# A change to a kernel

A Trainium2 kernel in raw Bass. Each change is traced through the code before it is run; then its result is given, and at the end why.

## The inputs

From the reference program:

~~~python
kernel_name = 'mk_recurrent_d2_jaxref_r8_4f5700'
~~~

The reference program's inputs, by name, type and shape:

~~~text
L0_attn_x: float32 [16, 256, 128]
L0_attn_Wq: float32 [128, 512]
L0_attn_Wk: float32 [128, 512]
L0_attn_Wv: float32 [128, 128]
L0_attn_Wg: float32 [128, 128]
L0_attn_Wgk1: float32 [128, 16]
L0_attn_Wgk2: float32 [16, 512]
L0_attn_bgk2: float32 [512]
L0_attn_Wo: float32 [128, 128]
L0_attn_gnw: float32 [32]
L0_ffn_Wg: float32 [8, 128]
L0_ffn_W1: float32 [8, 512, 128]
L0_ffn_b1: float32 [8, 512]
L0_ffn_Wo: float32 [128, 256]
L0_ffn_bo: float32 [128]
L1_attn_w_qkv: float32 [128, 384]
L1_attn_w_proj: float32 [128, 128]
L1_ffn_router_w: float32 [16, 128]
L1_ffn_router_bias: float32 [16]
L1_ffn_bank_mag: float32 [16, 128, 256]
L1_ffn_bank_freq: float32 [16, 128, 256]
L1_ffn_bank_phase: float32 [16, 256]
L1_ffn_bank_down: float32 [16, 256, 128]
L1_ffn_norm_w: float32 [128]
~~~

## The kernel

This version passes the check below. Parts that the changes do not touch are left out, as marked.

~~~python
import concourse.bass as bass
from concourse import mybir
from contextlib import ExitStack
from functools import partial
F32 = mybir.dt.float32
BF16 = mybir.dt.bfloat16
I32 = mybir.dt.int32
ACT = mybir.ActivationFunctionType
ALU = mybir.AluOpType
AX = mybir.AxisListType.X
NT, NB, NG = 32, 16, 8
EXPERTS = (8, 16)
# ... lines 13 to 20 left out
class Sig:
    def __init__(self, sem, per):
        self.sem, self.per = sem, per
    def at(self, unit, step=None):
        return self.sem, unit * self.per + (self.per if step is None else step + 1)
# ... lines 26 to 31 left out
        before, self.until[i] = self.until[i], until
# ... lines 33 to 35 left out
def build(nc, A, out):
    with ExitStack() as ctx:
# ... lines 38 to 57 left out
        xnT = sb(4096)
# ... lines 59 to 174 left out
        n_turned, n_moved = sig("norm_turned"), sig("norm_moved")
# ... lines 176 to 191 left out
        wo_mm, s0_done = sig("wo_mm"), sig("s0_done")
# ... lines 193 to 212 left out
        bank_of = {}
# ... lines 214 to 219 left out
        SQUARE, VARIANCE, SCALE, TURN, MOVE, LOGITS, CHOOSE = range(7)
        lags = ((1, 2, 3, 3, 4, 4, 5), (0, 1, 2, 2, 2, 3, 3))
        def due(l, stage, g):
            h = g - lags[l][stage]
            return h if 0 <= h < NG else None
        def walk(do):
            def mha(a, b):
                for i in range(a, b):
                    if i % 8 < 6:
                        do["mha1"](i // 8, i % 8 // 2, i % 2 * 2)
                    else:
                        do["mha2"](i // 8, i % 2)
            do["setup"]()
            for g in range(NG + 5):
                do["norm"](0, g)
                if g == 4:
                    do["set_gates"]()
            for t in range(-1, 1):
                for part in range(3):
                    do["gla"](t, part)
            do["route"](0)
            for t in range(1, 7):
                do["scatter"](0, t - 1, 6)
                if t == 1:
                    do["set_later"]()
                for part in range(3):
                    do["gla"](t, part)
                for c in range(8 * (t - 1) // 6, 8 * t // 6):
                    do["w1"](c)
            do["ffn0_begin"]()
            for g in range(19):
                for part in range(3):
                    do["ffn0"](g, part)
                    if 7 + g < 20:
                        do["gla"](7 + g, part)
            do["mha_begin"]()
            for g in range(NG + 5):
                do["join"](0, g)
                if g >= 2:
# ... lines 259 to 264 stand in the diff
                mha(36 + 4 * t, 40 + 4 * t)
                do["mf"](t)
            do["mf"](7)
            do["ffn1_begin"]()
            done, left = 64, 80
            for g in range(21):
                do["ffn1"](g, 0)
                do["ffn1"](g, 1)
                n = min(4, -(-left // (21 - g)))
                mha(done, done + (n + 1) // 2)
                do["ffn1"](g, 2)
                mha(done + (n + 1) // 2, done + n)
                done, left = done + n, left - n
            for g in range(NG + 5):
                do["last_join"](g)
            do["end"]()
        block = ctx.enter_context(nc.Block())
        @block.tensor
        def _(eng):
            rings = [Ring(psum[0:4])]
            o_banks, gate_banks = psum[4:6], psum[6:8]
            def bank(key, *until):
                b, before = rings[0].take(*until)
                for w in before:
                    eng.wait_ge(*w)
                bank_of[key] = b
                return b
            mm = partial(eng.matmul, start=True, stop=True, skip_group_check=True)
            def expert_logits(l, g):
                h, E = due(l, LOGITS, g), EXPERTS[l]
                if h is not None:
                    u = 8 * l + h
                    b = bank(("logits", u), l_moved.at(u))
                    eng.wait_ge(*n_moved.at(u))
                    if h == 0:
                        eng.wait_ge(*ld[f"rw{l}"].at(0))
                    for k in range(4):
                        t = 4 * h + k
                        i = mm(b[:, E * k:E * k + E], xnT[:, 128 * t:128 * t + 128], rw[l])
                    i.then_inc(logits.sem, 1)
                    if l == 0:
                        b = bank(("silu", h), silu_done.at(h))
                        if h == 0:
                            eng.wait_ge(*ld["wvg"].at(0))
                        mm(b[:, :], Wvg[:, 128:256], xnT[:, 512 * h:512 * h + 512]).then_inc(silu.sem, 1)
            def normed_turned(l, g):
                h = due(l, TURN, g)
                if h is not None:
                    u = 8 * l + h
                    b = bank(("norm", u), n_moved.at(u))
                    eng.wait_ge(*normed.at(u))
                    if u == 0:
                        eng.wait_ge(*ld["cst"].at(0))
                    for k in range(4):
# ... lines 319 to 329 stand in the diff
                eng.wait_ge(*chosen[l].at(1))
                eng.wait_ge(*set_dve.at(0, 3))
                for n, lhs in enumerate((trib, onesb)):
                    for i in range(2):
                        b = bank(("count", l, n, i), counts.at(l, 2 * n + i))
                        mm(b[:, 0:nh], lhs, O[:, nh * i:nh * i + nh]).then_inc(counted.sem, 1)
                if l == 1:
                    b = bank(("table", l), routed[l].at(0, 20))
                    eng.wait_ge(*routed[l].at(0, 19))
                    eng.wait_ge(*ld["phase"].at(0))
                    for c in range(2):
                        i = mm(b[:, 80 * c:80 * c + 80], phe[0:16, 128 * c:128 * c + 128], RS[l]["oh"][0:16, :])
                    i.then_inc(tabled.sem, 1)
            def gate_in(b):
                k = bank(("gate1", b), gate1_lo.at(b))
                if b == 0:
                    eng.wait_ge(*ld["gk1"].at(0))
                mm(k[0:80, 0:256], Wgk1, xnT[:, 256 * b:256 * b + 256]).then_inc(gate1.sem, 1)
            def gate_out(b):
                G = g1T[b % 2]
                eng.wait_ge(*gate1_lo.at(b))
                if b == 0:
                    eng.wait_ge(*set_dve.at(0, 3))
                for hp, k in enumerate(gate_banks):
                    if b > 0:
                        eng.wait_ge(*decay.at(b - 1, hp))
                    for h in range(2):
                        hh = 2 * hp + h
                        i = mm(k[:, 256 * h:256 * h + 256], Wgk2b[0:82, 128 * hh:128 * hh + 128], G[0:82, :])
                    i.then_inc(gate2.sem, 1)
            def queries_keys(b):
                cols = slice(256 * b, 256 * b + 256)
                for n in range(4):
# ... lines 363 to 365 left out
                    for h in range(2):
                        hh = 2 * (n % 2) + h
                        i = mm(k[:, 256 * h:256 * h + 256], (Wq, Wk)[n // 2][:, 128 * hh:128 * hh + 128], xnT[:, cols])
                    i.then_inc(qk.sem, 1)
            def values(b):
                k = bank(("v", b), v_moved.at(b))
                for u in range(2):
                    i = mm(k[:, 128 * u:128 * u + 128], xnT[:, 256 * b + 128 * u:256 * b + 128 * u + 128], Wvg[:, 0:128])
# ... lines 374 to 426 left out
            def project(b):
                k = bank(("wo", b), s0_done.at(b))
# ... lines 429 to 434 left out
            def gla(t, part):
                def at(b):
                    return 0 <= b < NB
# ... lines 438 to 480 left out
            def expert_up(l, g, j):
# ... lines 482 to 498 left out
                for c in range(4):
                    hi, lo = (Wv[:, z, 128 * c:128 * c + 128] for z in range(2))
                    k = bank_of[(("a", "b"), ("mag", "freq"))[l][c // 2], g, j // 2]
# ... lines 502 to 549 left out
            def queries_keys1(b, half):
                for n in (2 * half, 2 * half + 1):
                    k = bank(("qk1", b, n), m_qk_moved.at(b, n))
                    if n == 0:
                        eng.wait_ge(*n_moved.at(8 + b // 2))
                        if b == 0:
                            eng.wait_ge(*ld["qk"].at(0))
                    for z in range(2):
                        c = 128 * (2 * n + z)
                        j = mm(k[:, 256 * z:256 * z + 256], Wqk[:, c:c + 128], xnT[:, 256 * b:256 * b + 256])
                    j.then_inc(m_qk.sem, 1)
            def values1(b):
# ... lines 562 to 565 left out
                for u in range(2):
                    i = mm(k[:, 128 * u:128 * u + 128], xnT[:, 256 * b + 128 * u:256 * b + 128 * u + 128], Wv)
# ... lines 568 to 643 left out
                    queries_keys1(0, 0)
                    queries_keys1(0, 1)
                if t < NB:
                    s1_pair(t, n, i0)
                if 0 <= t - 1 < NB:
                    s2_pair(t - 1, n, i0)
                if n == 0 and i0 and 0 <= t - 2 < NB:
                    heads_out(t - 2)
                if n == 1 and i0 and 0 <= t - 2 < NB:
                    project1(t - 2)
            def mha2(t, part):
                if part == 0:
                    if t < NB:
                        values1(t)
                    if t + 1 < NB:
                        queries_keys1(t + 1, 0)
                    if t < NB:
                        maxima_turned(t)
                    if 0 <= t - 1 < NB:
                        weigh(t - 1, 0)
                        weigh(t - 1, 1)
                    return
                if t + 1 < NB:
                    queries_keys1(t + 1, 1)
                if 0 <= t - 1 < NB:
                    outputs_turned(t - 1)
            def all_banks():
                r = Ring(psum)
                for i in range(4):
                    r.until[i] = rings[0].until[(rings[0].n + i) % 4]
                r.banks = [rings[0].banks[(rings[0].n + i) % 4] for i in range(4)] + psum[4:8]
                for i in range(2):
                    r.until[4 + i], r.until[6 + i] = (o_y.at(NB - 1, i),), (decay.at(NB - 1, i),)
# ... lines 677 to 683 stand in the diff
        def _(eng):
            loaded = [None]
            def table(name):
                if loaded[0] != name:
                    eng.preload_act_table_set(name)
                    loaded[0] = name
            act = eng.activation
            def norm(l, g):
                h = due(l, SCALE, g)
                if h is not None:
                    u = 8 * l + h
                    k, xo = st[u % (8, 4)[l]], xn[:, 4 * h:4 * h + 4, :]
                    eng.wait_ge(*powed.at(u))
                    for j in range(4):
                        act(xo[:, j], xo[:, j], ACT.Identity, scale=k[:, 8 + j:9 + j]).then_inc(normed.sem, 1)
                h = due(l, SQUARE, g)
                if h is not None:
                    u = 8 * l + h
                    eng.wait_ge(*centred.at(u))
                    if u == 8:
                        eng.wait_ge(*s0_done.at(NB - 1))
# ... lines 705 to 721 stand in the diff
                act(cexp[:, 128 * h:128 * h + 128], cexp[:, 128 * h:128 * h + 128], ACT.Exp).then_inc(chosen_exp.sem, 1)
            def route(l):
                nh = 32 * EXPERTS[l]
                if l == 1:
                    eng.wait_ge(*varied.at(15))
                eng.wait_ge(*chosen[l].at(1))
                for n, dst in enumerate(("cu", "to")):
                    for i in range(2):
                        eng.wait_ge(*counted.at(l, 2 * n + i))
                        act(RS[l][dst][:, nh * i:nh * i + nh], bank_of["count", l, n, i][:, 0:nh], ACT.Copy).then_inc(counts.sem, 1)
                if l == 0:
                    spread(0)
                    spread(1)
                table(EXP_LN)
                eng.wait_ge(*routed[l].at(0, (19, 21)[l]))
                act(RS[l]["q"], RS[l]["q"], ACT.Exp).then_inc(routed_exp.sem, 1)
            def w1(c):
                b = yb0[c % 2]
                eng.wait_ge(ld_w1[c % 2].sem, 16 * (c // 2 + 1))
                act(W1[:, 0, 512 * c:512 * c + 512], b, ACT.Copy).then_inc(w1_hi.sem, 1)
            def mf(c):
                b = rbuf[c % 2]
                eng.wait_ge(ld_mf[c % 2].sem, 16 * (c // 2 + 1))
                act(MF[:, 0, 1024 * c:1024 * c + 1024], b, ACT.Copy).then_inc(mf_hi.sem, 1)
            def gate_moved(b):
                k = bank_of["gate1", b]
                eng.wait_ge(*gate1.at(b))
                if b < 2:
                    eng.wait_ge(*set_pool.at(0, 3))
                else:
                    eng.wait_ge(*gate2.at(b - 2))
                act(g1T[b % 2][0:80, :], k[0:80, 0:256], ACT.Copy).then_inc(gate1_hi.sem, 1)
            def gate_logs(b):
# ... lines 755 to 774 left out
            def keys_moved(b):
                for u in range(2):
# ... lines 777 to 779 left out
                    act(bufKT[b % 2][:, 512 * u:512 * u + 512], bank_of["kt", b, u][:, :], ACT.Copy).then_inc(kt_moved.sem, 1)
            def values_moved(b):
# ... lines 782 to 786 left out
                k = bank_of["v", b][:, 0:256].rearrange("p (u h d) -> p u h d", u=2, h=4)
                for c in range(2):
                    p = slice(64 * c, 64 * c + 64)
                    act(bufV[b % 3][p, :, :, c, :], k[p], ACT.Copy).then_inc(v_moved.sem, 1)
# ... lines 791 to 805 left out
            def attended(b):
                eng.wait_ge(*wo_mm.at(b))
                act(s_all[:, 2 * b:2 * b + 2, :].rearrange("p t d -> p (t d)"), bank_of["wo", b][:, 0:256], ACT.Copy).then_inc(s0_done.sem, 1)
            def gla(t, part):
                def at(b):
                    return 0 <= b < NB
# ... lines 812 to 830 left out
            def hi(l, g):
# ... lines 832 to 836 left out
                act(xTb[g % 2][:, 0, :], bank_of["turn", l, g][:, :], ACT.Copy).then_inc(x_hi[l].sem, 1)
            def gates0(g, p):
# ... lines 839 to 844 left out
                act(thb[p], bank_of["b", g, p][:, :], ACT.Tanh, scale=0.5).then_inc(f0_tanh.sem, 1)
# ... lines 846 to 850 left out
            def hidden1(g, p):
# ... lines 852 to 864 left out
                act(T[:, cs], bank_of["mag", g, p][:, :], ACT.Tanh).then_inc(f1_act.sem, 1)
                act(U[:, cs], bank_of["freq", g, p][:, :], ACT.Abs).then_inc(f1_act.sem, 1)
# ... lines 867 to 889 left out
            def moved1(g):
# ... lines 891 to 893 left out
                act(yb1[g % 2], bank_of["down", 1, g][:, :], ACT.Copy).then_inc(y_out[1].sem, 1)
            def join(l, g):
                if g < NG:
                    Y = cbuf[g].rearrange("p (k t d) -> p k t d", k=2, t=4)
                    w1 = wts[0][0][:, 4 * g:4 * g + 4]
# ... lines 899 to 901 left out
                    for j in range(4):
                        eng.wait_ge(*j_summed.at(g, j))
                        act(Y[:, 1, j], Y[:, 0, j], ACT.Silu, scale=w1[:, j:j + 1]).then_inc(j_tanh.sem, 1)
# ... lines 905 to 919 left out
            def heads_hi(b, half):
                for n in (2 * half, 2 * half + 1):
# ... lines 922 to 928 left out
                    act(hiT[n % 2], bank_of["qk1", b, n][:, :], ACT.Copy).then_inc(m_qk_hi.sem, 1)
            def values_moved1(b):
# ... lines 931 to 935 left out
                act(Ve[b % 2][:, :, :, 0:8], bank_of["v1", b][:, 0:256].rearrange("p (t h c) -> p t h c", t=2, h=16), ACT.Copy).then_inc(m_v_moved.sem, 1)
            def maxima_moved(b):
# ... lines 938 to 940 left out
                act(negT, bank_of["neg", b][:, :].bitcast(BF16)[:, 0:256], ACT.Copy).then_inc(m_neg_moved.sem, 1)
            def exps(b, n, i0):
# ... lines 943 to 945 left out
                for i in (i0, i0 + 1):
# ... lines 947 to 952 left out
                    act(PT[kt_][:, i, gs[0]:gs[0] + len(gs), :], bank_of["s2", b, n, i][:, :].rearrange("p (g q) -> p g q", q=w), ACT.Exp,
                        scale=8 ** -0.5).then_inc(m_exp.sem, 1)
            def weighed_moved(b):
# ... lines 956 to 958 left out
                act(OT[0], bank_of["pv", b, 0][:, :], ACT.Copy).then_inc(m_pv_act.sem, 1)
            def heads_moved(b):
                eng.wait_ge(*m_yt.at(b))
                if b == 0:
                    eng.wait_ge(*m_set.at(0))
                else:
                    eng.wait_ge(*m_proj.at(b - 1))
                act(yT, bank_of["yt", b][:, 0:256], ACT.Copy).then_inc(m_yt_moved.sem, 1)
            def projected(b):
                eng.wait_ge(*m_proj.at(b))
                eng.wait_ge(*joined.at(b // 2))
                act(s_all[:, 2 * b:2 * b + 2, :].rearrange("p t d -> p (t d)"), bank_of["proj", b][:, 0:256], ACT.Copy).then_inc(s1_done.sem, 1)
            def mha1(t, n, i0):
                if t == 0 and n == 0 and i0 == 0:
                    heads_hi(0, 0)
                    heads_hi(0, 1)
                if 0 <= t - 1 < NB:
                    exps(t - 1, n, i0)
                if n == 0 and i0 and 0 <= t - 2 < NB:
                    heads_moved(t - 2)
                if n == 1 and i0 and 0 <= t - 2 < NB:
                    projected(t - 2)
            def mha2(t, part):
                if part == 0:
                    if t < NB:
                        values_moved1(t)
                    if t + 1 < NB:
                        heads_hi(t + 1, 0)
                    if t < NB:
                        maxima_moved(t)
                    if 0 <= t - 1 < NB:
                        weighed_moved(t - 1)
                    return
                if t + 1 < NB:
# ... lines 993 to 999 stand in the diff
        def _(eng):
            tt, ts, stt, cp = eng.tensor_tensor, eng.tensor_scalar, eng.scalar_tensor_tensor, eng.tensor_copy
            red = partial(eng.tensor_reduce, axis=AX)
            def setup():
                eng.wait_ge(*ld["cst"].at(0))
                ts(idt, thr, part, None, ALU.add).then_inc(id_table.sem, 1)
            def set_gates():
                eng.wait_ge(*ld["gk2"].at(0))
                cp(Wgk2b[0:82, :], Wgk2[0:82, :]).then_inc(set_dve.sem, 1)
                for o, i in ((trib, tri), (onesb, ones)):
                    cp(o, i).then_inc(set_dve.sem, 1)
                eng.wait_ge(*set_dve.at(0, 0))
                tt(Wgk2b[64:81, :], Wgk2[64:81, :], Wgk2b[64:81, :], ALU.subtract).then_inc(set_dve.sem, 1)
            def set_later():
                for o, i in ((identb, ident), (negb, negm_c), (negtb, negm_r)):
                    cp(o, i).then_inc(set_dve.sem, 1)
                for g in range(4):
                    ts(selb[:, g, :], ones, picks[:, g:g + 1], None, ALU.mult).then_inc(set_dve.sem, 1)
                eng.wait_ge(*ld["wo"].at(0))
                eng.wait_ge(*ld["gnw"].at(0))
                ts(Wo, Wo, gnw, None, ALU.mult).then_inc(set_dve.sem, 1)
                eng.wait_ge(*ld["b1"].at(0))
                cp(b1r, b1f).then_inc(set_dve.sem, 1)
                for n, c in enumerate(b_part):
                    eng.wait_ge(*set_dve.at(0, 12 + 2 * n))
                    stt(b1f, b1r, c, b1f, ALU.mult, ALU.add).then_inc(set_dve.sem, 1)
                    eng.wait_ge(*set_dve.at(0, 13 + 2 * n))
                    cp(b1r, b1f).then_inc(set_dve.sem, 1)
            def norm(l, g):
                h = due(l, VARIANCE, g)
                if h is not None:
                    u = 8 * l + h
                    va = st[u % (8, 4)[l]][:, 4:8]
                    eng.wait_ge(*squared.at(u))
                    red(va, sqb[l][u % 2].rearrange("p (t d) -> p t d", t=4), op=ALU.add).then_inc(varied.sem, 1)
                    eng.wait_ge(*varied.at(u, 0))
                    ts(va, va, 1.0 / 128, 1e-5, ALU.mult, ALU.add).then_inc(varied.sem, 1)
                if g < NG:
                    u = 8 * l + g
                    mu = st[u % (8, 4)[l]][:, 0:4]
                    xg, xo = x[:, 4 * g:4 * g + 4, :], xn[:, 4 * g:4 * g + 4, :]
                    eng.wait_ge(*(ld_x[g].at(0) if l == 0 else joined.at(u - 8)))
                    if u >= 8:
                        eng.wait_ge(*normed.at(u - 4))
                    red(mu, xg, op=ALU.add).then_inc(centred.sem, 1)
                    eng.wait_ge(*centred.at(u, 0))
                    if u == 8:
                        for i in range(16):
                            eng.wait_ge(*last_scatter(0, i))
                    stt(xo, bc(mu, 2, [128, 4, 128]), -1.0 / 128, xg, ALU.mult, ALU.add).then_inc(centred.sem, 1)
                h = due(l, MOVE, g)
# ... lines 1051 to 1056 stand in the diff
                    L = RS[l]["cu"][:, n * h:n * h + n]
                    eng.wait_ge(*logits.at(u))
                    if u == 8:
                        eng.wait_ge(*s0_done.at(NB - 1))
                        eng.wait_ge(*up[0].at(17))
                        eng.wait_ge(*ld["rb"].at(0))
                    if l == 0:
                        cp(L, bank_of["logits", u][:, 0:n]).then_inc(l_moved.sem, 1)
                    else:
                        sh = [128, 4, E]
                        tt(L.rearrange("p (t e) -> p t e", e=E), bank_of["logits", u][:, 0:n].rearrange("p (t e) -> p t e", e=E), bc(rb, 1, sh),
                           ALU.add).then_inc(l_moved.sem, 1)
                    if h % 4 == 3:
                        choose(l, h // 4)
            def choose(l, h):
                E, C, Z = EXPERTS[l], chosen[l], 16 * EXPERTS[l]
                sh = [128, 16, E]
                L3 = RS[l]["cu"][:, Z * h:Z * h + Z].rearrange("p (t e) -> p t e", e=E)
                cand = RS[l]["to"][:, 0:Z].rearrange("p (t e) -> p t e", e=E)
                ix = RS[l]["ix"][:, 0:16]
                Oem = one_hot[:, 0:64 * E].rearrange("p (e k t) -> p e k t", e=E, k=2)
                tsh = slice(16 * h, 16 * h + 16)
                rv = bc(rev[l], 1, sh)
                eng.wait_ge(*l_moved.at(8 * l + 4 * h + 3))
                if h:
                    eng.wait_ge(*C.at(h - 1))
                s = 0
                for k in range(2):
                    mk, pick = best[k][:, tsh], Oem[:, :, k, tsh].rearrange("p e t -> p t e")
                    red(mk, L3, op=ALU.max).then_inc(C.sem, 1)
                    eng.wait_ge(*C.at(h, s))
                    tt(cand, L3, bc(mk, 2, sh), ALU.is_equal).then_inc(C.sem, 1)
                    eng.wait_ge(*C.at(h, s + 1))
# ... lines 1090 to 1104 left out
            def route(l):
# ... lines 1106 to 1137 left out
                if l == 1:
                    step(ts(R["oh"], ef, part, None, ALU.is_equal), 19)
                    eng.wait_ge(*tabled.at(0))
                    step(ts(pht, bank_of["table", l][:, 0:160], 0.1 + 1.5707963267948966, INV2PI, ALU.add, ALU.mult), 20)
                k = (19, 21)[l]
                (w1, w2), z, q, ix = wts[l], total, R["q"], R["ix"]
                step(tt(q, best[1], best[0], ALU.subtract), k)
                eng.wait_ge(*routed_exp.at(l))
                if l == 0:
# ... lines 1147 to 1154 left out
                    step(tt(w1, z, ix, ALU.mult), k + 8)
                else:
                    step(ts(ix, q, 1.0, None, ALU.add), k + 1)
                    step(tt(w1, ix, ix, ALU.mult), k + 2)
                    step(ts(w1, w1, 1e-6, None, ALU.mult), k + 3)
                    step(cp(w2, q), k + 4)
            def w1(c):
# ... lines 1162 to 1167 left out
            def gate_low(b):
                G, k = g1T[b % 2], bank_of["gate1", b]
# ... lines 1170 to 1183 left out
            def masked(b):
# ... lines 1185 to 1187 left out
                tt(bufAT[b % 2].rearrange("p (a c) -> p a c", a=8), bank_of["att", b][:, :].rearrange("p (a c) -> p a c", a=8),
                   bc(maskA, 1, [128, 8, 64]), ALU.mult).then_inc(att_masked.sem, 1)
            def states(b):
                k4, S = bank_of["kv", b][:, :].rearrange("p (u h c d) -> p u h c d", u=2, h=4, c=2), bufS
# ... lines 1192 to 1209 left out
            def scaled(b):
                for n in range(4):
                    k, hs = bank_of["qk", b, n], slice(512 * (n % 2), 512 * (n % 2) + 512)
# ... lines 1213 to 1230 left out
            def gla(t, part):
                def at(b):
                    return 0 <= b < NB
# ... lines 1234 to 1251 left out
            def lo(l, g):
                eng.wait_ge(*x_hi[l].at(g))
                tt(xTb[g % 2][:, 1, :], bank_of["turn", l, g][:, :], xTb[g % 2][:, 0, :], ALU.subtract).then_inc(x_lo[l].sem, 1)
            def hidden0(g, p):
# ... lines 1256 to 1261 left out
                stt(hb[g % 2][:, 512 * p:512 * p + 512], thb[p], 1.0, bank_of["a", g, p][:, :], ALU.add, ALU.mult).then_inc(f0_h.sem, 1)
            def biased0(g):
# ... lines 1264 to 1270 left out
                tt(y.rearrange("p (j d) -> p j d", j=4), bank_of["down", 0, g][:, :].rearrange("p (j d) -> p j d", j=4), bc(bo_b, 1, sh),
# ... lines 1272 to 1288 left out
            def relu1(g, p):
# ... lines 1290 to 1295 left out
                ts(R[:, cs], bank_of["freq", g, p][:, :], 0.0, INV2PI, ALU.max, ALU.mult).then_inc(f1_relu.sem, 1)
# ... lines 1297 to 1335 left out
            def mha_begin():
# ... lines 1337 to 1339 left out
                eng.wait_ge(*s0_done.at(NB - 1))
# ... lines 1341 to 1347 left out
            def heads_split(b, half):
                for n in (2 * half, 2 * half + 1):
# ... lines 1350 to 1353 left out
                    stt(T, hiT[n % 2], low_of[n // 2], bank_of["qk1", b, n][:, :], ALU.mult, ALU.add).then_inc(m_qk_moved.sem, 1)
            def maxima(b, n, i0):
                u, gs = S1_ROUNDS[n]
                for i in (i0, i0 + 1):
                    kv_ = bank_of["s1", b, n, i][:, :].rearrange("p (g c) -> p g c", c=128 * (u + 1))
# ... lines 1359 to 1365 left out
            def weighed_moved(b):
                eng.wait_ge(*m_pv.at(b, 1))
                if b > 0:
                    eng.wait_ge(*m_ot.at(b - 1))
                else:
                    eng.wait_ge(*m_set.at(0))
                cp(OT[1], bank_of["pv", b, 1][:, :]).then_inc(m_pv_dve.sem, 1)
            def heads(b):
                for u in range(2):
                    k = bank_of["ot", b, u][:, :].rearrange("p (h c) -> p h c", c=32)
                    r = ry[:, 16 * u:16 * u + 16]
                    eng.wait_ge(*m_ot.at(b, u))
                    if u == 0 and b > 0:
                        eng.wait_ge(*m_yt.at(b - 1))
                        eng.wait_ge(*m_y.at(b - 1))
                    eng.reciprocal(r, k[:, :, 8:9].rearrange("p h o -> p (h o)")).then_inc(m_y.sem, 1)
                    eng.wait_ge(*m_y.at(b, 2 * u))
                    tt(yt[:, 128 * u:128 * u + 128].rearrange("p (h c) -> p h c", h=16), k[:, :, 0:8], bc(r, 2, [128, 16, 8]), ALU.mult).then_inc(m_y.sem, 1)
            def mha1(t, n, i0):
                if t == 0 and n == 0 and i0 == 0:
                    heads_split(0, 0)
                    heads_split(0, 1)
                if t < NB:
                    maxima(t, n, i0)
            def mha2(t, part):
                if part == 0:
                    if t + 1 < NB:
                        heads_split(t + 1, 0)
                    if 0 <= t - 1 < NB:
                        weighed_moved(t - 1)
                    return
                if t + 1 < NB:
                    heads_split(t + 1, 1)
                if 0 <= t - 1 < NB:
# ... lines 1400 to 1406 stand in the diff
        def _(eng):
            tt = eng.tensor_tensor
            def setup():
                eng.memset(half, -0.5).then_inc(set_pool.sem, 1)
                eng.memset(zero, 0.0).then_inc(set_pool.sem, 1)
                eng.wait_ge(*ld["cst"].at(0))
                eng.wait_ge(*set_pool.at(0, 1))
                eng.tensor_copy(zero_id, pads).then_inc(padded.sem, 1)
                for b in range(2):
                    eng.memset(g1T[b][0:96, :], 1.0).then_inc(set_pool.sem, 1)
                eng.memset(smask, 1.0).then_inc(set_pool.sem, 1)
                eng.wait_ge(*set_pool.at(0, 4))
                eng.memset(smask.rearrange("p (c i) -> p c i", i=64)[:, :, 0:1], 0.0).then_inc(set_pool.sem, 1)
                for b in bufV:
                    eng.memset(b, 0.0).then_inc(set_pool.sem, 1)
            def set_later():
                eng.wait_ge(*ld["wo0"].at(0))
                eng.tensor_scalar(Wo0, Wo0, 0.5, None, ALU.mult).then_inc(set_pool.sem, 1)
                eng.wait_ge(*ld["proj"].at(0))
                eng.tensor_scalar(Wproj, Wproj, 0.5, None, ALU.mult).then_inc(set_pool.sem, 2)
            def begin0():
                set_later()
                ids(0, 0)
            def power(o, n):
                return tt(o, o, half[:, 0:n], ALU.pow)
            def norm(l, g):
                h = due(l, VARIANCE, g)
                if h is not None:
                    u = 8 * l + h
                    k = st[u % (8, 4)[l]]
                    eng.wait_ge(*varied.at(u))
                    if u == 0:
                        eng.wait_ge(*set_pool.at(0, 0))
                    tt(k[:, 8:12], k[:, 4:8], half[:, 0:4], ALU.pow).then_inc(powed.sem, 1)
            def route(l):
                eng.wait_ge(*chosen[l].at(1))
                eng.memset(RS[l]["onesc"], 1.0).then_inc(routed_ones.sem, 1)
            def scatter(l, i, n):
# ... lines 1445 to 1494 left out
            def gla(t, part):
# ... lines 1496 to 1507 left out
            def product1(g):
                T, U = tb[g % 2], ub[g % 2]
                eng.wait_ge(*f1_sin.at(g))
                tt(T, T, U, ALU.mult).then_inc(f1_h.sem, 1)
            def experts1(g, part):
                if part == 0 and g >= 1:
                    product1(g - 1)
                if part == 0 and g + 1 < GROUPS[1]:
                    ids(1, g + 1)
                if part == 1:
                    ffn1(g)
                if part == 2 and g >= 1:
                    store(1, g - 1)
            def join(l, g):
                h = g - 1
                if 0 <= h < NG:
                    ya = cbuf[h][:, 512:1024]
                    xg, s = (a[:, 4 * h:4 * h + 4, :].rearrange("p t d -> p (t d)") for a in (x, s_all))
                    eng.wait_ge(*j_tanh.at(h))
                    eng.wait_ge(*s0_done.at(2 * h + 1))
                    tt(ya, ya, s, ALU.mult).then_inc(joined.sem, 1)
                    eng.wait_ge(*joined.at(h, 0))
                    tt(xg, xg, ya, ALU.add).then_inc(joined.sem, 1)
            def last_join(g):
                h = g - 5
                if 0 <= h < NG:
                    xg = x[:, 4 * h:4 * h + 4, :].rearrange("p t d -> p (t d)")
                    eng.wait_ge(*j_gated.at(h))
                    tt(xg, xg, cbuf[h][:, 512:1024], ALU.add).then_inc(last_joined.sem, 1)
                h = g - 2
                if 0 <= h < NG:
                    ms = st[4 + h % 4][:, 0:4]
                    eng.wait_ge(*j_dve.at(h, 1))
# ... lines 1541 to 1547 stand in the diff
        def _(eng):
            dma = eng.dma_start
            xd = A["x"].rearrange("(t p) d -> p t d", p=128)
            od = out.rearrange("(t p) d -> p t d", p=128)
            def setup():
                dma(x[:, 0:4, :], xd[:, 0:4, :]).then_inc(ld_x[0].sem, 16)
                dma(cst, A["cst"]).then_inc(ld["cst"].sem, 16)
                for g in range(1, NG):
                    dma(x[:, 4 * g:4 * g + 4, :], xd[:, 4 * g:4 * g + 4, :]).then_inc(ld_x[g].sem, 16)
                for name, o, a in (("rw0", rw[0], "rw0"), ("gk1", Wgk1, "Wgk1"), ("gk2", Wgk2[0:82, :], "Wgk2"), ("wq", Wq, "Wq"),
                                   ("wk", Wk, "Wk"), ("wvg", Wvg, "Wvg"), ("wo", Wo, "Wo"), ("gnw", gnw, "gnw"), ("b1", b1f, "b1"), ("sel", b1s, "sel"),
                                   ("wo0", Wo0, "Wo0"), ("bo", bo_b, "bo")):
                    dma(o, A[a]).then_inc(ld[name].sem, 16)
                eng.wait_ge(*padded.at(0))
                for l, G in enumerate(GROUPS):
                    for o in range(0, G * 512, 1024):
                        dma(xs[l][o:o + 1024, :].rearrange("(p r) d -> p (r d)", p=128), zero).then_inc(zeroed[l].sem, 16)
                for name, o, a in (("v", Wv, "Wv"), ("proj", Wproj, "Wproj"), ("rw1", rw[1], "rw1"), ("rb", rb, "rb"), ("nw", nw, "nw")):
                    dma(o, A[a]).then_inc(ld[name].sem, 16)
                for c in range(8):
                    if c >= 2:
                        eng.wait_ge(*w1_lo.at(c - 2))
                    dma(yb0[c % 2], A["W1"][:, 512 * c:512 * c + 512]).then_inc(ld_w1[c % 2].sem, 16)
            def rows(l, g):
                b = (xsb0, xsb1)[l][g % 2]
                src = xs[l][512 * g:512 * g + 512, :].rearrange("(j p) d -> p j d", p=128)
                if g >= 2:
                    eng.wait_ge(*turned[l].at(g - 2))
                    eng.wait_ge(*ids_moved[l].at(g - 2))
                dma(b.rearrange("p (j d) -> p j d", j=4), src).then_inc(ld_rows[g % 2].sem, 16)
            def begin(l):
                for i in range(16):
                    eng.wait_ge(*last_scatter(l, i))
# ... lines 1581 to 1592 left out
            def mha_begin():
                eng.wait_ge(*s0_done.at(NB - 1))
                for i in range(2):
                    eng.wait_ge(stored_y[i].sem, outputs_stored(0, 9))
                dma(Wqk, A["Wqk"]).then_inc(ld["qk"].sem, 16)
            def route(l):
                if l == 1:
                                        dma(phe[0:16, :], A["phase"]).then_inc(ld["phase"].sem, 16)
            def mf(c):
                if c >= 2:
                    eng.wait_ge(*mf_lo.at(c - 2))
                else:
                    eng.wait_ge(*routed[1].at(0))
                dma(rbuf[c % 2], A["MF"][:, 1024 * c:1024 * c + 1024]).then_inc(ld_mf[c % 2].sem, 16)
                if c == 1:
                    dma(DN, A["DN"]).then_inc(ld["DN"].sem, 16)
            def fetch(l, g):
                Y = cbuf[g].rearrange("p (k t d) -> p k t d", k=2, t=4)
                for k in range(2):
                    src = ys[l][4096 * k + 512 * g:4096 * k + 512 * g + 512, :].rearrange("(t p) d -> p t d", p=128)
                    dma(Y[:, k], src).then_inc(ld_x[g].sem, 16)
            def join(l, g):
                if g == 0:
                    eng.wait_ge(*pn.at(NB - 1))
                    for h in range(NG):
                        fetch(l, h)
            def last_join(g):
                if g == 0:
                    for i in range(2):
                        eng.wait_ge(stored_y[i].sem, outputs_stored(1, 10))
                    for h in range(NG):
                        fetch(1, h)
                h = g - 5
                if 0 <= h < NG:
                    eng.wait_ge(*last_joined.at(h))
                    dma(od[:, 4 * h:4 * h + 4, :], x[:, 4 * h:4 * h + 4, :]).then_inc(stored.sem, 16)
            def end():
# ... lines 1630 to 1636 stand in the diff
    import numpy as np
    a = {}
    c = np.ascontiguousarray
    a["x"] = c(v["L0_attn_x"].reshape(4096, 128))
    a["Wq"], a["Wk"] = c(v["L0_attn_Wq"]), c(v["L0_attn_Wk"])
    a["Wvg"] = c(np.concatenate([v["L0_attn_Wv"], v["L0_attn_Wg"]], axis=1))
    w1, w2, b2 = v["L0_attn_Wgk1"], v["L0_attn_Wgk2"], v["L0_attn_bgk2"][None, :]
    z1, z2 = np.zeros((128, 16), np.float32), np.zeros((16, 512), np.float32)
    a["Wgk1"] = c(np.concatenate([w1, z1, w1, z1, w1], axis=1))
    a["Wgk2"] = c(np.concatenate([w2, z2, w2, z2, w2, b2, b2], axis=0))
    a["Wo"] = c(v["L0_attn_Wo"])
    a["gnw"] = c(np.tile(v["L0_attn_gnw"], 4)[:, None])
    a["rw0"] = c(v["L0_ffn_Wg"].T)
    a["W1"] = c(v["L0_ffn_W1"].transpose(2, 0, 1).reshape(128, 4096))
    pad = np.zeros((104, 1), np.float32)
    a["b1"] = c(np.concatenate([np.tile(v["L0_ffn_b1"], (3, 1)), np.tile(pad, (1, 512))]))
    a["sel"] = c(np.concatenate([np.tile(np.repeat(np.eye(8), 128, axis=1), (3, 1)), np.tile(pad, (1, 1024))]).astype(mybir.dt.np(BF16)))
    a["Wo0"] = c(v["L0_ffn_Wo"].T.reshape(2, 128, 128).transpose(1, 0, 2))
    a["bo"] = c(np.broadcast_to(v["L0_ffn_bo"], (128, 128)))
    a["Wv"], a["Wproj"] = c(v["L1_attn_w_qkv"][:, 256:]), c(v["L1_attn_w_proj"])
    a["Wqk"] = c(np.tile(v["L1_attn_w_qkv"][:, :256].reshape(128, 32, 1, 8), (1, 1, 4, 1)).reshape(128, 1024))
    a["rw1"] = c(v["L1_ffn_router_w"].T)
    a["rb"] = c(np.broadcast_to(v["L1_ffn_router_bias"], (128, 16)))
    mf = np.concatenate([v["L1_ffn_bank_mag"].transpose(1, 0, 2), v["L1_ffn_bank_freq"].transpose(1, 0, 2)], axis=2)
    a["MF"] = c(mf.reshape(128, 16 * 512))
    a["phase"] = c(v["L1_ffn_bank_phase"])
    a["DN"] = c(v["L1_ffn_bank_down"].reshape(16, 2, 128, 128).transpose(2, 0, 1, 3).reshape(128, 4096))
    a["nw"] = c(np.broadcast_to(v["L1_ffn_norm_w"], (128, 128)))
    i = np.arange(128)
    later = i[:, None] < i[None, :]
    one = np.ones((128, 1))
    cst = [np.eye(128), later, np.ones((128, 128)), np.equal(i[:, None] // 32, i[None, :] // 32) / 32,
           np.where(later, -1e30, 0.0), one * (8 - np.arange(8)), one * (16 - np.arange(16)),
# ... lines 1670 to 1690 left out
~~~

## The check

Each version is built for the chip and then run in the instruction-level simulator with its race detector on. The run must end, and the outputs must be finite and agree with the reference within bounds. A version can fail by a data race, a semaphore race, a deadlock, NaN or inf, wrong values, a read of memory that it has not written, or a refusal by the build. The simulator fills memory that was never written with NaN and refuses most reads of bytes that still belong to an earlier tile.

## Change 1, to the kernel above

~~~diff
--- before.py
+++ after.py
@@ -259,6 +259,8 @@
                     do["norm"](1, g - 2)
                 if g >= 4:
                     mha(4 * (g - 4), 4 * (g - 3))
+                if g >= 2:
+                    do["norm_end"](g - 2)
             do["route"](1)
             for t in range(7):
                 do["scatter"](1, t, 7)
@@ -319,11 +321,12 @@
                         i = eng.transpose(b[:, 128 * k:128 * k + 128], xn[:, 4 * h + k, :], ident)
                     i.then_inc(n_turned.sem, 1)
             def norm(l, g):
-                if l == 1:
+                if l == 0:
+                    normed_turned(l, g)
                     expert_logits(l, g)
-                normed_turned(l, g)
-                if l == 0:
-                    expert_logits(l, g)
+            def norm_end(g):
+                expert_logits(1, g)
+                normed_turned(1, g)
             def route(l):
                 N, O = 64 * EXPERTS[l], one_hot[:, 0:64 * EXPERTS[l]]
                 nh = N // 2
@@ -677,7 +680,7 @@
                 rings[0] = r
             def nothing(*_):
                 pass
-            walk({"setup": nothing, "set_gates": nothing, "set_later": nothing, "norm": norm, "gla": gla, "route": route, "scatter": nothing, "w1": nothing,
+            walk({"setup": nothing, "set_gates": nothing, "set_later": nothing, "norm": norm, "norm_end": norm_end, "gla": gla, "route": route, "scatter": nothing, "w1": nothing,
                   "ffn0_begin": lambda: turn(0, 0), "ffn0": ffn0, "mha_begin": all_banks, "join": nothing, "last_join": nothing, "mha1": mha1, "mha2": mha2,
                   "mf": nothing, "ffn1_begin": lambda: turn(1, 0), "ffn1": ffn1, "end": nothing})
         @block.scalar
@@ -705,17 +708,18 @@
                     if h >= 2:
                         eng.wait_ge(*varied.at(u - 2, 0))
                     act(sqb[l][h % 2].rearrange("p (t d) -> p t d", t=4), xn[:, 4 * h:4 * h + 4, :], ACT.Square).then_inc(squared.sem, 1)
-                h = due(l, MOVE, g)
-                if h is not None and l == 1:
-                    u = 8 + h
-                    eng.wait_ge(*n_turned.at(u))
-                    eng.wait_ge(*s0_done.at(2 * h + 1))
-                    act(xnT[:, 512 * h:512 * h + 512], bank_of["norm", u][:, :], ACT.Copy).then_inc(n_moved.sem, 1)
                 h = due(l, CHOOSE, g)
                 if h is not None and l == 0:
                     table(TANH_SIN)
                     eng.wait_ge(*silu.at(h))
                     act(s_all[:, 4 * h:4 * h + 4, :].rearrange("p t d -> p (t d)"), bank_of["silu", h][:, :], ACT.Silu).then_inc(silu_done.sem, 1)
+            def norm_end(g):
+                h = due(1, MOVE, g)
+                if h is not None:
+                    u = 8 + h
+                    eng.wait_ge(*n_turned.at(u))
+                    eng.wait_ge(*s0_done.at(2 * h + 1))
+                    act(xnT[:, 512 * h:512 * h + 512], bank_of["norm", u][:, :], ACT.Copy).then_inc(n_moved.sem, 1)
             def spread(h):
                 table(EXP_LN)
                 eng.wait_ge(*chosen[0].at(h, 5))
@@ -993,7 +997,7 @@
                     heads_hi(t + 1, 1)
             def nothing(*_):
                 pass
-            walk({"setup": nothing, "set_gates": nothing, "set_later": nothing, "norm": norm, "gla": gla, "route": route, "scatter": nothing, "w1": w1,
+            walk({"setup": nothing, "set_gates": nothing, "set_later": nothing, "norm": norm, "norm_end": norm_end, "gla": gla, "route": route, "scatter": nothing, "w1": w1,
                   "ffn0_begin": lambda: hi(0, 0), "ffn0": ffn0, "mha_begin": nothing, "join": join, "last_join": last_join, "mha1": mha1, "mha2": mha2,
                   "mf": mf, "ffn1_begin": lambda: hi(1, 0), "ffn1": ffn1, "end": nothing})
         @block.vector
@@ -1051,6 +1055,11 @@
                 if h is not None and l == 0:
                     eng.wait_ge(*n_turned.at(h))
                     cp(xnT[:, 512 * h:512 * h + 512], bank_of["norm", h][:, :]).then_inc(n_moved.sem, 1)
+                if l == 0:
+                    logits_taken(l, g)
+            def norm_end(g):
+                logits_taken(1, g)
+            def logits_taken(l, g):
                 h, E = due(l, CHOOSE, g), EXPERTS[l]
                 if h is not None:
                     u, n = 8 * l + h, 4 * E
@@ -1400,7 +1409,7 @@
                     heads(t - 1)
             def nothing(*_):
                 pass
-            walk({"setup": setup, "set_gates": set_gates, "set_later": set_later, "norm": norm, "gla": gla, "route": route, "scatter": nothing, "w1": w1,
+            walk({"setup": setup, "set_gates": set_gates, "set_later": set_later, "norm": norm, "norm_end": norm_end, "gla": gla, "route": route, "scatter": nothing, "w1": w1,
                   "ffn0_begin": lambda: lo(0, 0), "ffn0": ffn0, "mha_begin": mha_begin, "join": join, "last_join": last_join, "mha1": mha1, "mha2": mha2,
                   "mf": mf, "ffn1_begin": lambda: lo(1, 0), "ffn1": ffn1, "end": nothing})
         @block.gpsimd
@@ -1541,7 +1550,7 @@
                     power(ms, 4).then_inc(j_pow.sem, 1)
             def nothing(*_):
                 pass
-            walk({"setup": setup, "set_gates": nothing, "set_later": nothing, "norm": norm, "gla": gla, "route": route, "scatter": scatter, "w1": nothing,
+            walk({"setup": setup, "set_gates": nothing, "set_later": nothing, "norm": norm, "norm_end": nothing, "gla": gla, "route": route, "scatter": scatter, "w1": nothing,
                   "ffn0_begin": begin0, "ffn0": experts0, "mha_begin": nothing, "join": join, "last_join": last_join, "mha1": nothing, "mha2": nothing,
                   "mf": nothing, "ffn1_begin": lambda: ids(1, 0), "ffn1": experts1, "end": nothing})
         @block.sync
@@ -1630,7 +1639,7 @@
                 eng.wait_ge(stored.sem, 16 * NG)
             def nothing(*_):
                 pass
-            walk({"setup": setup, "set_gates": nothing, "set_later": nothing, "norm": nothing, "gla": nothing, "route": route, "scatter": nothing, "w1": nothing,
+            walk({"setup": setup, "set_gates": nothing, "set_later": nothing, "norm": nothing, "norm_end": nothing, "gla": nothing, "route": route, "scatter": nothing, "w1": nothing,
                   "ffn0_begin": lambda: begin(0), "ffn0": experts0, "mha_begin": mha_begin, "join": join, "last_join": last_join, "mha1": nothing,
                   "mha2": nothing, "mf": mf, "ffn1_begin": lambda: begin(1), "ffn1": experts1, "end": end})
 def _layout(v):
~~~

### Trace

1. The hunks in order.
 - `walk`: the post-`mha_begin` loop gains `do["norm_end"](g - 2)` for g >= 2, placed after `mha(4 * (g - 4), 4 * (g - 3))`.
 - Tensor: `norm` works only for l == 0. `norm_end(g)` does `expert_logits(1, g)` and then `normed_turned(1, g)`. It touches ring banks, `n_turned`, `logits`, and reads of `xn` and `xnT`.
 - Tensor dispatch dict gains the key.
 - Scalar: the layer 1 copy of the turned bank into `xnT` (`n_moved`) leaves `norm` for `norm_end`; dict key added.
 - Vector: the CHOOSE part (`l_moved`, `choose`) becomes `logits_taken`, called from `norm` for l == 0 and from `norm_end` for l == 1; dict key added.
 - Pool and sync: dict key mapped to `nothing`.

2. Names and build. The `walk` body indexes `do["norm_end"]`, and all five engines' dicts carry it. In the vector block `norm` and `norm_end` call `logits_taken`, which is defined below them but before `walk` runs, so the closure resolves. The scalar reads `bank_of["norm", u]`. The tensor block is traced first in full and stores that key in `bank()`, so the lookup is filled. No operand changes shape, memory or engine.

3. Layer 0. On tensor, the old order for l == 0 was `normed_turned` and then `expert_logits`, and the new body keeps it. On vector, `if l == 0: logits_taken(l, g)` follows the MOVE part as before. On scalar, the l == 0 CHOOSE part still sits after SCALE and SQUARE. The layer 0 streams are unchanged.

4. Lags for layer 1 are `(0, 1, 2, 2, 2, 3, 3)`: SQUARE 0, VARIANCE 1, SCALE 2, TURN 2, MOVE 2, LOGITS 3, CHOOSE 3. The argument is G = g - 2.
 - g = 2, G = 0: SQUARE h = 0 and centring of u = 8. TURN gives h = -2, hence None. `norm_end(0)` emits nothing.
 - g = 3, G = 1: VARIANCE h = 0. TURN h = -1, None. `norm_end(1)` emits nothing.
 - g = 4, G = 2: SCALE h = 0 in `norm`; TURN h = 0 and MOVE h = 0 in `norm_end(2)`. LOGITS h = -1, None.
 - g = 12, G = 10: LOGITS and CHOOSE h = 7, the last; TURN h = 8, None.
 So all eight groups are still turned, moved and chosen before `route(1)`.

5. What stands between `norm` and `norm_end` at g = 4? The call is `mha(0, 4)`, with i = 0, 1, 2, 3, all with i % 8 < 6. The calls are `mha1(0, 0, 0)`, `mha1(0, 0, 2)`, `mha1(0, 1, 0)` and `mha1(0, 1, 2)`. In the old order the tensor queue had already received `normed_turned(1, 2)`, the transposes of u = 8, before these.

6. Does `mha1(0, 0, 0)` need the moved group? On tensor `mha1` contains `queries_keys1(0, 0)` and `queries_keys1(0, 1)` ahead of `s1_pair(t, n, i0)`. The header and guard of that function are among the left-out lines. The scalar and vector counterparts print the guard `t == 0 and n == 0 and i0 == 0`. Whichever first call of t = 0 holds them, the products for b = 0 are made inside this `mha(0, 4)` stretch, since round n = 0 of `s1_pair` for t = 0 consumes them.
 `queries_keys1(0, 0)` at n == 0 issues `eng.wait_ge(*n_moved.at(8 + b // 2))`, which is `n_moved.at(8)`.

7. The value. `n_moved = sig("norm_moved")`, and each move has one `then_inc(n_moved.sem, 1)`. `at(8)` with one increment per unit is 8 + 1 = 9. Layer 0's vector copies for h = 0..7 give 8. The ninth increment can come only from the scalar's `act(xnT[:, 512 * h...], bank_of["norm", u]...)` with u = 8. That copy is now in `norm_end(2)`.

8. Who enables the ninth increment? The scalar copy first waits for `n_turned.at(8)`. That is raised by the fourth transpose of `normed_turned(1, 2)` on tensor, which now comes from tensor's `norm_end(2)`, after `mha(0, 4)`. The waiting instruction is earlier in the same tensor stream. A `wait_ge` holds the sequencer of its engine until the value is met. The Trainium skill's tensor engine page says the only reordering there is LDWEIGHTS pulled ahead of in-flight matmuls, with matmuls in program order. The transposes cannot pass the wait. The cycle has two edges: tensor waits for `n_moved` >= 9, and that needs tensor's own later transposes.

9. Could another path raise `n_moved` to 9? The printed increments are the vector's `cp` under `l == 0` and the scalar's copy in `norm_end`. The vector cannot give more than eight. No other printed line increments it.

10. The scalar side closes a second cycle. At g = 4 its `mha1(0, 0, 0)` calls `heads_hi(0, 0)`, whose copy reads `bank_of["qk1", b, n]`. That bank's producer is the blocked `queries_keys1`, and the wait line itself is left out. Assuming it waits on `m_qk`, the scalar stops before its own `norm_end(2)` too. The tensor cycle alone is already enough.

11. Later trips, for completeness. Group h is turned at g = h + 4, after units 4h to 4h + 3. For h = 3 the stretch is i = 12..15, with t = 1, and `queries_keys1(2, ...)` at i = 14 and 15 needs `n_moved.at(9)`, turned at g = 5. That holds. For t + 1 = 4 (h = 7, g = 11) it needs `n_moved.at(10)`, made at g = 6. That holds as well. `values1(t)` reads columns of group t // 2, moved long before. Only the first block, b = 0, needs the group moved in the same trip.

12. Does anything fail earlier? Up to g = 3 the layer 1 streams match the passing version, because `norm_end` emits nothing there and centring, SQUARE and VARIANCE keep their places. At g = 4 SCALE for u = 8 still runs in `norm`. The new ring order starts only at g = 4: `bank(("qk1", 0, 0), ...)` is taken where `bank(("norm", 8), ...)` used to be. It takes the oldest bank of the ring and waits for its former user, work already finished in earlier phases. No race precedes the block.

13. Weighing. The blocked wait holds on every schedule: tensor needs `n_moved` at 9 while the transposes feeding it stand behind that wait in the same queue. Nothing else in the change is reached before it. The forecast is a deadlock in the first attention stretch, at outer g = 4.

Verdict before the run: it deadlocks (chance of passing: 3 in 100).

### Result

The version deadlocked.

~~~text
DeadlockException: Deadlock detected!
simulate(): machine quiescent with 10 timeline(s) still parked — deadlock:
  Core 0: ACT waits for PE, PE waits for ACT.
  Core 0: ACT is stuck at I-18716 (EventSemaphore, just before kernel.py:933): m_qk (Sem235) is 0 and must be >= 1. PE I-7539 (Matmult, kernel.py:562) would add 1, but comes 2 instructions after I-7537, where PE is stuck; 63 more instructions would add to it.
  Core 0: PE is stuck at I-7537 (EventSemaphore, just before kernel.py:562): norm_moved (Sem163) is 8 and must be >= 9. ACT I-18728 (Activation, kernel.py:722) would add 1, but comes 8 instructions after I-18716, where ACT is stuck; 7 more instructions would add to it.
  Core 0: DVE is stuck at I-21304 (TensorScalarPtr, kernel.py:1363): m_qk_hi (Sem236) is 0 and must be >= 1. ACT I-18717 (Activation, kernel.py:933) would add 1, but comes 1 instruction after I-18716, where ACT is stuck; 63 more instructions would add to it.
  Core 0: PL is stuck at I-23380 (TensorTensor, kernel.py:1449): norm_varied (Sem158) is 20 and must be >= 22. DVE I-21334 (TensorReduce, kernel.py:1038) would add 1, but comes 17 instructions after I-21304, where DVE is stuck; 11 more instructions would
~~~

## Trying a fix

Steps 6 to 8 and 10 hold: PE I-7537 needs norm_moved 9 and sees 8; ACT is parked on m_qk eight instructions before the move at I-18728. Only the first group needs its turn and move before `mha(0, 4)`; the later groups can keep the new place.

~~~diff
--- before.py
+++ after.py
@@ -258,7 +258,9 @@
                 if g >= 2:
                     do["norm"](1, g - 2)
+                if g == 4:
+                    do["norm_end"](2)
                 if g >= 4:
                     mha(4 * (g - 4), 4 * (g - 3))
-                if g >= 2:
+                if g > 4:
                     do["norm_end"](g - 2)
             do["route"](1)
~~~

At g = 4 the transposes and the copy of unit 8 precede `queries_keys1(0, 0)`, so `n_moved` reaches 9. From g = 5 each attention block uses a group moved in an earlier trip, and the last `norm_end(10)` precedes `route(1)`. Calls for g = 2 and 3 emitted nothing. The new risk is the later place of the vector waits at u == 8, on which a left-out buffer reuse could rest, and the changed ring order. Both are likely harmless. Chance of passing: 87 in 100.

The patched version passed the check.

The run confirms that placing `norm_end(2)` ahead of `mha(0, 4)` cures the cycle and that the new ring order and the later vector waits at u == 8 pass this check; the patched version was not run on a chip. It gives up the new place for one group's turn and copy; seven keep it, and so do all logits. The tensor and scalar `norm` could hold that group's part instead.

## Why change 1 failed

A wait on an in-order engine must not stand ahead of that engine's own work which its increment needs. Before change 1, `norm(1, 2)` issued the transposes and the copy of u = 8 ahead of `mha(0, 4)`, which protected the first products.

A chip would hang too: the waits are in the code, and the Trainium skill's page on debugging hangs lists unsatisfiable semaphore waits as a cause of hangs.

The trace in hindsight. The forecast was right, and steps 7 and 8 decided it.

Step 10 assumed that the scalar waits on `m_qk`, a left-out line; the message settles it. It prints the ACT–PE pair, whereas the cycle within PE rests on the code alone. Step 6 rested on the left-out header and guard of tensor's `mha1`, and step 12 on the left-out `Ring.take`; the message shows PE past that take. The patched version passed with the order of this one group restored, which agrees with step 11 on the later trips.

To carry over. When a producer is moved behind a block of other work in a shared walk, follow each wait in that block, the first trip included, back to the increments that it needs, through the other engines as well: none of them may depend on work that stands behind the wait on the waiting engine.
